# A change to a kernel

A Trainium2 kernel in raw Bass. Each change is traced through the code before it is run; then its result is given, and at the end why.

## The inputs

The reference program's inputs, by name, type and shape:

~~~text
x: float32 [4, 512, 256]
ctx_1024: float32 [4, 512, 256]
L0_ffn_rms_w: float32 [256]
L0_ffn_gate_w: float32 [8, 256]
L0_ffn_W1: float32 [8, 256, 1024]
L0_ffn_b1: float32 [8, 1024]
L0_ffn_W2: float32 [8, 1024, 256]
L0_ffn_b2: float32 [8, 256]
L1_xattn_Wq: float32 [256, 256]
L1_xattn_bq: float32 [256]
L1_xattn_Wk: float32 [256, 256]
L1_xattn_bk: float32 [256]
L1_xattn_Wv: float32 [256, 256]
L1_xattn_bv: float32 [256]
L1_xattn_Wo: float32 [256, 256]
L1_xattn_bo: float32 [256]
L1_ffn_gate_w: float32 [256, 8]
L1_ffn_w1: float32 [8, 256, 1024]
L1_ffn_w2: float32 [8, 1024, 256]
~~~

## The kernel

This version passes the check below. Parts that the changes do not touch are left out, as marked.

~~~python
from contextlib import ExitStack
import concourse.bass as bass
from concourse import mybir
ALU = mybir.AluOpType
ACT = mybir.ActivationFunctionType
AX = mybir.AxisListType
F32 = mybir.dt.float32
F32R = mybir.dt.float32r
BF16 = mybir.dt.bfloat16
I32 = mybir.dt.int32
U32 = mybir.dt.uint32
P = 128
B, T, D = 4, 512, 256
H, HD = 16, 16
E, F = 8, 1024
NT = B * T // P
TB = T // P
DC = D // P
FC = F // P
HG = 4
NG = H // HG
SLOTS = B * NG
STEPS = SLOTS * TB
VW = 32
PAIR = 2
HALF_P = P // 2
QK_ROWS = 3 * HD
BIAS_ROWS = 4
MAX_ROWS = 2 * PAIR
AHEAD = 8
SEL_TILES = B * T // P + E - 1
# ... lines 32 to 38 left out
        self.eng, self.sem, self.n = eng, sem, 0
# ... lines 40 to 55 left out
    for _ in range(3):
# ... lines 57 to 59 left out
class Memory:
# ... lines 61 to 67 stand in the diff
        for n in range(n_pieces.get(job[0], 1)):
            pieces.setdefault((t, pos), []).append((job, n))
            if n + 1 < n_pieces.get(job[0], 1):
                t, pos = (t, 1) if pos == 0 else (t + 1, 0)
        ended.setdefault((t, pos), []).append(job)
    for s in range(SLOTS):
        put(("m", s), 4 * s - 4)
    if layer == 0:
        first = [("q", 0), ("q", 1)]
        q_at = {i: (-6, -4)[i % 2] if i < 4 else 16 * (i // 2) - (26, 22)[i % 2] for i in range(2, 2 * B)}
# ... lines 78 to 91 stand in the diff
        for b in range(B):
# ... lines 93 to 99 left out
    steps = range(-AHEAD, STEPS + 12)
    index = {}
    for job in first + [job for t in steps for pos in range(2) for job, n in pieces.get((t, pos), []) if n == 0]:
        index[job] = len(index)
# ... lines 104 to 109 left out
        for half in range(2):
# ... lines 111 to 115 left out
def attention(nc, m, layer, dram):
    first, pieces, ended, steps, index, q_at = attention_schedule(layer)
# ... lines 118 to 120 left out
    M_ROWS = QK_ROWS + n_bias
    S_ROWS = M_ROWS + MAX_ROWS
    NV = 2 if layer == 0 else B
    with ExitStack() as ctx:
        def sb(name, shape, dt):
            return ctx.enter_context(nc.sbuf_tensor(f"a{layer}_{name}", shape, dt))
        def sem(name):
            return m.ctx.enter_context(nc.semaphore(f"a{layer}_{name}"))
        ka = sb("ka", [P, 2, NG, PAIR, T], F32R)
# ... lines 130 to 138 stand in the diff
        neg_max = sb("neg_max", [P, 2, TB, 2, 2, PAIR], F32R)
# ... lines 140 to 145 left out
        rstd = sb("rstd", [P, NT], F32)
# ... lines 147 to 152 stand in the diff
            sin_t = sb("sin_t", [P, T], F32)
            turn_a = sb("turn_a", [P, 2, DC, 2 * P], F32)
# ... lines 155 to 177 stand in the diff
        xn_ready = sem("xn_ready")
        misc_full = sem("misc_full")
        misc_free = sem("misc_free")
# ... lines 181 to 186 left out
        v_ready = sem("v_ready")
        pv_done = sem("pv_done")
# ... lines 189 to 191 left out
        pool_chain = sem("pool_chain")
# ... lines 193 to 200 stand in the diff
        channels = "(c p) t -> p c t"
# ... lines 202 to 207 stand in the diff
        def store_keys(eng, b):
            for r, part in enumerate((0, 0, 1)):
                eng.dma_start(k_scr[b, r].rearrange(channels, p=P), kst[:, part].bitcast(F32)).then_inc(k_stored if b else k_first, 16)
# ... lines 211 to 219 left out
        def split_keys(eng, chain, b):
            keys_free(eng, b)
            chain.link(eng.tensor_copy(kst[:, 0], kf[:]))
            eng.tensor_tensor(kst[:, 1], kf[:], kst[:, 0].bitcast(F32), ALU.subtract).then_inc(k_ready, 1)
        def rotated_keys(eng, chain, b):
            eng.wait_ge(ctx_in[b % 2], 16 * n_ctx * (b // 2 + 1))
            if b:
                eng.wait_ge(k_ready, b)
            eng.tensor_tensor(kf[:], ctx_t[:, b % 2], cos_t[:].unsqueeze(1).to_broadcast([P, DC, T]), ALU.mult)
            eng.tensor_tensor(kf2[:, 0], ctx_t[:, b % 2, 1], sin_t[:], ALU.mult)
            chain.link(eng.tensor_tensor(kf2[:, 1], ctx_t[:, b % 2, 0], sin_t[:], ALU.mult))
            eng.tensor_tensor(kf[:, 0], kf[:, 0], kf2[:, 0], ALU.subtract)
            chain.link(eng.tensor_tensor(kf[:, 1], kf[:, 1], kf2[:, 1], ALU.add))
            split_keys(eng, chain, b)
        def split_queries(eng, chain, i):
# ... lines 235 to 249 left out
            eng.tensor_tensor(qst[:, j, 1], q, qst[:, j, 0].bitcast(F32), ALU.subtract).then_inc(q_ready, 1)
        with nc.Block() as block:
# ... lines 252 to 288 stand in the diff
                    if b >= 2:
                        sp.wait_ge(st_full, 8 * (s - 2 * NG + 1))
                    for par in range(2):
                        rows = slice(par * HALF_P + M_ROWS, par * HALF_P + S_ROWS)
                        sp.dma_start(qa[rows, b % 2, g].bitcast(F32),
                                     max_t[MAX_ROWS * par:MAX_ROWS * (par + 1), s % 2].bitcast(F32).unsqueeze(1).to_broadcast([MAX_ROWS, PAIR, T])).then_inc(max_in[s % 2], 16)
                if layer == 0:
# ... lines 296 to 299 left out
                    sp.dma_start(sin_t[:], dram["sin_t"]).then_inc(consts_in, 16)
                    sp.dma_start(ctx_v[:, 0], dram["ctx"][0].rearrange("p (j d) -> p j d", j=TB)).then_inc(ctx_in[0], 16)
                    for b in range(1, B):
                        load_x(b)
# ... lines 304 to 329 stand in the diff
                        for part in range(2):
# ... lines 331 to 336 left out
            def _(pool):
# ... lines 338 to 352 left out
                def queries(i):
                    split_queries(pool, chain, i)
                    if i >= 2:
# ... lines 356 to 394 stand in the diff
                            if t == max(16 * b - 33, -AHEAD):
# ... lines 396 to 398 left out
                    for pos in range(2):
# ... lines 400 to 409 stand in the diff
                                pool.wait_ge(misc_free, index[job] + 1)
                                xs = x[:, TB * b:TB * (b + 1), g * HG * HD:(g + 1) * HG * HD]
                                pool.tensor_tensor(xs, xs, att[:, s % 2], ALU.add).then_inc(att_added, 1)
                    if layer == 1:
# ... lines 414 to 419 stand in the diff
            def _(pe):
                def job_m(job, n):
# ... lines 422 to 427 left out
                def job_o(job, n):
                    s = job[1]
                    pe.wait_ge(out_copied, s + 1)
                    for qt in range(TB):
                        ins = pe.transpose(misc[:, qt * P:(qt + 1) * P], out_sb[:, s % 2, qt * P:(qt + 1) * P], m.ident[:])
# ... lines 433 to 461 stand in the diff
                    for qt in range(TB):
                        ins = pe.transpose(misc[:, qt * P:(qt + 1) * P], att[:, qt, c * P:(c + 1) * P], m.ident[:])
                    return ins
                def job_a(job, jj):
                    _, b, half = job
                    qt = 2 * half + jj
                    pe.wait_ge(misc_free, index["at", b, 1] + 1)
# ... lines 469 to 479 stand in the diff
                        ins.then_inc(misc_full, 1)
                def take_unit(kind, n):
                    at = place[kind, n]
# ... lines 483 to 486 left out
                def maxima_scores(n):
# ... lines 488 to 490 left out
                    p, qt = w // TB, w % TB
# ... lines 492 to 498 stand in the diff
                        ins = pe.matmul(to[:, par], qa[rows, b % 2, g, p, qt * P:(qt + 1) * P], ka[rows, b % 2, g, p], start=True, stop=True)
# ... lines 500 to 513 left out
                def weigh(t, half):
# ... lines 515 to 518 left out
                    cols = slice(half * T // 2, (half + 1) * T // 2)
# ... lines 520 to 526 stand in the diff
                                pe.wait_ge(out_copied, s)
# ... lines 528 to 530 left out
                    if half == 1:
# ... lines 532 to 541 stand in the diff
                        scores(2 * t + half)
# ... lines 543 to 547 left out
            def _(act):
                def act_job(job):
                    if job[0] in ("o", "a"):
                        return
                    act.wait_ge(misc_full, index[job] + 1)
                    if job[0] == "m":
                        s = job[1]
                        if s >= 2:
# ... lines 556 to 588 stand in the diff
                        k = 2 * i + j
                        to, of = xn[:, i % 2, j], x[:, k]
                        if layer == 0:
# ... lines 592 to 605 stand in the diff
                            normed(i)
# ... lines 607 to 622 left out
            def _(dve):
                chain = Counter(dve, dve_chain)
                def added(b):
                    dve.wait_ge(x_in[b], 16)
                    y = probs[:].rearrange("p a h t -> p (a h t)")
                    for i in range(TB * b, TB * (b + 1)):
                        ins = dve.scalar_tensor_tensor(x[:, i], y[:, D * i:D * (i + 1)], m.score[:, i:i + 1], x[:, i], ALU.mult, ALU.add)
                    chain.link(ins)
                def tile_stats(b0, b1):
                    tiles = range(TB * b0, TB * b1)
                    cols = slice(TB * b0, TB * b1)
                    for i in tiles:
                        if layer == 0:
                            dve.wait_ge(x_in[i // TB], 16)
                        ins = dve.bn_stats(stats[:, i], x[:, i])
                    chain.link(ins)
                    for i in tiles:
                        ins = dve.bn_aggr(mv[:, i], stats[:, i])
                    chain.link(ins)
                    rsqrt(dve, chain, rstd[:, cols], mv[:, cols, 1], [z[:, cols] for z in tmp], 1.0, LN_EPS)
                    dve.scalar_tensor_tensor(neg_mean[:, cols], mv[:, cols, 0], -1.0, rstd[:, cols], ALU.mult, ALU.mult).then_inc(stats_done, 1)
# ... lines 644 to 683 left out
                if layer == 0:
                    dve.wait_ge(consts_in, 16 * n_const)
# ... lines 686 to 700 stand in the diff
        def sem(name):
            return m.ctx.enter_context(nc.semaphore(f"e0_{name}"))
        x = m.x
        xn = sb("xn", [P, NT, D], F32)
        xnt = sb("xnt", [P, 4, DC, 2, P], F32)
# ... lines 706 to 709 left out
        steps = sb("steps", [P, NT], F32)
        before = sb("before", [P, E, E], F32)
# ... lines 712 to 744 left out
        high = sb("high", [P, SEL_TILES], F32)
# ... lines 746 to 750 left out
        xs = sb("xs", [P, 2, D], F32)
# ... lines 752 to 757 stand in the diff
        xl_ready = sem("xl_ready")
        xt_full = sem("xt_full")
        xt_copied = sem("xt_copied")
# ... lines 761 to 777 left out
# ... lines 778 to 783 stand in the diff
        with nc.Block() as block:
            @block.sync
            def _(sp):
                for dst, src in consts:
                    sp.dma_start(dst[:], dram[src]).then_inc(consts_in, 16)
# ... lines 789 to 794 stand in the diff
# ... lines 795 to 799 left out
# ... lines 800 to 805 stand in the diff
            def _(pool):
# ... lines 807 to 816 left out
                for n in range(n_tiles):
                    gather(n + 2)
                    pool.wait_ge(y_copied, n + 1)
# ... lines 820 to 830 stand in the diff
                        act.wait_ge(w2_in[k], 16 * it + 16)
                        wait_from(act, y_full, n - 1)
                        for half in range(2):
                            act.wait_ge(h_full, 2 * n + half + 1)
# ... lines 835 to 841 left out
            def _(pe):
# ... lines 843 to 849 stand in the diff
                        if r >= 4:
                            pe.wait_ge(xt_copied, r - 3)
# ... lines 852 to 859 left out
                    pe.wait_ge(xt_copied, r - 1)
                    for j in range(2):
                        i = 2 * (r - 2) + j
# ... lines 863 to 870 stand in the diff
                              onehot_b[:, i:i + 1].to_broadcast([P, NT - 1 - i, E]), start=(i == 0), stop=False, skip_group_check=True)
                pe.matmul(m.ps_misc[:, 0:NT * E], upper_b[:], flat, start=False, stop=True, skip_group_check=True)
# ... lines 873 to 879 stand in the diff
                ins.then_inc(table_full, 1)
                def turn(k):
# ... lines 882 to 888 stand in the diff
                def turn_of_loop(it, ks=range(2)):
                    for k in ks:
# ... lines 891 to 906 left out
                        for fc in range(FC):
                            if fc % 4 == 0:
                                pe.wait_ge(hid_ready, 8 * n + 4 + fc)
                            ins = pe.matmul(m.ps_max[:, k, 0:D], hid[:, k, fc], wts[:, k, w1_cols + fc * D:w1_cols + (fc + 1) * D], start=(fc == 0), stop=(fc == FC - 1))
# ... lines 911 to 916 stand in the diff
# ... lines 917 to 997 left out
def moe_top_k(nc, m, dram):
    with ExitStack() as ctx:
        def sb(name, shape, dt):
            return ctx.enter_context(nc.sbuf_tensor(f"e1_{name}", shape, dt))
        def sem(name):
            return m.ctx.enter_context(nc.semaphore(f"e1_{name}"))
# ... lines 1004 to 1009 left out
        xn = sb("xn", [P, NT, D], F32)
        xnt = sb("xnt", [P, 4, 2, DC, P], F32)
# ... lines 1012 to 1023 left out
        rows = sb("rows", [PICKS, 2, T // 2], F32)
# ... lines 1025 to 1028 left out
        first = sb("first", [P, NE], F32)
# ... lines 1030 to 1040 left out
        consts_in = sem("consts_in")
# ... lines 1042 to 1046 left out
        xt_copied = sem("xt_copied")
# ... lines 1048 to 1077 left out
        with nc.Block() as block:
# ... lines 1079 to 1162 left out
                def keep_awake(n):
                    for _ in range(n):
                        pe.matmul(m.ps_st[:, 3, 0:P], m.ident[:], m.ident[:], start=True, stop=True)
# ... lines 1166 to 1235 left out
            def _(dve):
# ... lines 1237 to 1312 left out
                for b in range(B):
# ... lines 1314 to 1317 left out
                    dve.tensor_tensor(x[:, TB * b:TB * (b + 1)], x[:, TB * b:TB * (b + 1)], half_b[:, b % 2], ALU.add).then_inc(out_ready, 1)
# ... lines 1319 to 1324 stand in the diff
    m.ps_ring = ctx.enter_context(nc.psum_tensor("ps_ring", [P, 6, 512], F32))
    m.ps_max = m.ps_ring[:, 0:2]
    m.ps_st = m.ps_ring[:, 2:6]
    m.ps_out = ctx.enter_context(nc.psum_tensor("ps_out", [P, 512], F32))
    m.ps_misc = ctx.enter_context(nc.psum_tensor("ps_misc", [P, 512], F32))
    m.ident_in = ctx.enter_context(nc.semaphore("ident_in"))
    for name, shape in (("q_scr", (B, 3, D, T)), ("k_scr", (B, 3, D, T)),
                        ("ys", (B * T + SEL_TILES * P, D)), ("xl", (B * T, D)), ("acc", (B * T, D))):
        dram[name] = nc.dram_tensor(f"scratch_{name}", shape, F32).ap()
# ... lines 1334 to 1337 left out
        _, stages = setup(nc, ctx, dram)
# ... lines 1339 to 1351 left out
    bias = (scaled[:, None] * np.arange(T, dtype=f)[None]).reshape(NG, PAIR, 2, T).transpose(2, 0, 1, 3).astype(f)
# ... lines 1353 to 1374 left out
def laid_out(np, i):
    chunks = lambda w: np.ascontiguousarray(w.reshape(DC, P, -1).transpose(1, 0, 2))
    ctx = np.asarray(i["ctx_1024"])
    turned = np.arange(D).reshape(H // 2, 2, HD).transpose(2, 1, 0).reshape(D)
    ctx_t = ctx.transpose(0, 2, 1)[:, turned].reshape(B, DC, P, T).transpose(0, 2, 1, 3).reshape(B, P, DC * T)
    tiled = lambda a: np.ascontiguousarray(a.reshape(B, TB, P, D).transpose(0, 2, 1, 3).reshape(B, P, TB * D))
    rep = lambda v: np.ascontiguousarray(np.broadcast_to(v, (P, v.shape[-1])))
# ... lines 1382 to 1387 left out
    return {
# ... lines 1389 to 1392 left out
# ... lines 1393 to 1399 stand in the diff
def kernel(**inputs):
# ... lines 1401 to 1405 left out
    arrays, dram = {}, {}
    for name, a in {**laid_out(np, inputs), **shape_constants(np)}.items():
        arrays[f"in_{name}"] = a
        dram[name] = nc.dram_tensor(f"in_{name}", a.shape, _mybir.dt.from_np(a.dtype), kind="ExternalInput").ap()
    dram["out"] = nc.dram_tensor("out_x", (B, T, D), F32, kind="ExternalOutput").ap()
    program(nc, dram)
    return run(nc, [arrays], core_ids=[0]).results[0]["out_x"]
~~~

## The check

Each version is built for the chip and then run in the instruction-level simulator with its race detector on. The run must end, and the outputs must be finite and agree with the reference within bounds. A version can fail by a data race, a semaphore race, a deadlock, NaN or inf, wrong values, a read of memory that it has not written, or a refusal by the build. The simulator fills memory that was never written with NaN and refuses most reads of bytes that still belong to an earlier tile.

## Change 1, to the kernel above

~~~diff
--- before.py
+++ after.py
@@ -61,7 +61,7 @@
     pass
 def attention_schedule(layer):
     pieces, ended = {}, {}
-    n_pieces = {"k": 2, "v": 2, "a": 2}
+    n_pieces = {"a": 2}
     if layer == 1:
         n_pieces["q"] = 2
     def put(job, t, pos=1):
@@ -78,14 +78,11 @@
         for i, t in q_at.items():
             put(("q", i), t)
     else:
-        first = [("k", 0, 0), ("k", 0, 1), ("v", 0, 0), ("v", 0, 1), ("k", 1, 0), ("k", 1, 1)]
-        first += [("qt", 0), ("qt", 1), ("q", 0), ("q", 1), ("v", 1, 0), ("v", 1, 1), ("k", 2, 0), ("k", 2, 1)]
+        first = [("qt", 0), ("qt", 1), ("q", 0), ("q", 1)]
         q_at = {i: (-7, -5)[i % 2] if i < 4 else 16 * (i // 2) - (30, 26)[i % 2] for i in range(2, 2 * B)}
         for i, t in q_at.items():
             put(("qt", i), t)
             put(("q", i), t + 1, 0)
-        for n, job in enumerate((("v", 2, 0), ("v", 2, 1), ("k", 3, 0), ("k", 3, 1), ("v", 3, 0), ("v", 3, 1))):
-            put(job, (-2, 1, 5, 9, 10, 13)[n], 0)
     for s in range(SLOTS):
         put(("o", s), 4 * s + 7)
     if layer == 1:
@@ -130,9 +127,6 @@
         qa = sb("qa", [P, 2, NG, PAIR, T], F32R)
         probs = sb("probs", [P, 3, HG, T], F32)
         vaug = sb("vaug", [P, NV, TB, H, VW], F32)
-        ctx_t = sb("ctx_t", [P, 2, DC, T], F32)
-        kf = sb("kf", [P, DC, T], F32)
-        kst = sb("kst", [P, 2, DC, T], F32R)
         qx = sb("qx", [P, 2, DC, 2 * P], F32)
         qst = sb("qst", [P, 2, 2, DC, 2 * P], F32R)
         xn = sb("xn", [P, 2, 2, D], F32)
@@ -147,6 +141,9 @@
         neg_mean = sb("neg_mean", [P, NT], F32)
         tmp = [sb(f"tmp{i}", [P, NT], F32) for i in range(2)]
         if layer == 0:
+            ctx_t = sb("ctx_t", [P, 2, DC, T], F32)
+            kf = sb("kf", [P, DC, T], F32)
+            kst = sb("kst", [P, 2, DC, T], F32R)
             ctx_v = sb("ctx_v", [P, 2, TB, D], F32)
             kf2 = sb("kf2", [P, DC, T], F32)
             cos_t = sb("cos_t", [P, T], F32)
@@ -155,23 +152,28 @@
             turn_b = sb("turn_b", [P, 2, DC, 2 * P], F32)
             att = sb("att", [P, 2, TB, HG * HD], F32)
         else:
-            wq, wk, wv, wo = (sb(f"w{c}", [P, DC, D], F32) for c in "qkvo")
-            bqk = sb("bqk", [P, 2, DC], F32)
-            bv = sb("bv", [P, D], F32)
-            bo = sb("bo", [P, D], F32)
+            wq, wv, wo, bqk, ctx_t = m.wq, m.wv, m.wo, m.bqk, m.ctx_t
+            bo = sb("bo_all", [P, D], F32)
+            exp_first = sb("exp_first", [P, 1], F32)
             xnt = sb("xnt", [P, 2, DC, 2 * P], F32)
             att = sb("att", [P, TB, D], F32)
             att_t = sb("att_t", [P, DC, T], F32)
         x_in = [sem(f"x_in{b}") for b in range(B)]
-        consts_in = sem("consts_in")
+        if layer == 0:
+            consts_in = sem("consts_in")
+            ctx_in = [sem(f"ctx_in{i}") for i in range(2)]
+            k_ready = sem("k_ready")
+            k_first = sem("k_first")
+            k_stored = sem("k_stored")
+        else:
+            k_loaded = [[sem(f"k_loaded{i}{part}") for part in range(2)] for i in range(2)]
+            v_full = sem("v_full")
+            bo_full = sem("bo_full")
+            bo_ready = sem("bo_ready")
         rows_in = sem("rows_in")
-        ctx_in = [sem(f"ctx_in{i}") for i in range(2)]
         vaug_set = sem("vaug_set")
-        k_ready = sem("k_ready")
         q_ready = sem("q_ready")
-        k_first = sem("k_first")
         q_first = sem("q_first")
-        k_stored = sem("k_stored")
         q_stored = [sem(f"q_stored{i}") for i in range(2)]
         loaded = [sem(f"loaded{i}") for i in range(2)]
         stats_done = sem("stats_done")
@@ -193,8 +195,8 @@
         x = m.x
         misc = m.ps_misc
         ring = m.ps_ring
-        n_const = 2 if layer == 0 else 7
-        n_ctx = 2 if layer == 0 else 1
+        n_const = 2
+        n_ctx = 2
         n_rows = 6 if layer == 0 else 2
         k_scr = dram["k_scr"]
         q_scr = dram["q_scr"]
@@ -202,6 +204,8 @@
         def unit(kind, n):
             r = 2 * (place[kind, n] % 3)
             return ring[:, r:r + 2]
+        def bank(job):
+            return ring[:, index[job]] if layer == 1 and job in first else misc
         def groups(b, part):
             cut = 1 if b == 0 else 2
             return (0, cut) if part == 0 else (cut, NG)
@@ -252,37 +256,44 @@
             @block.sync
             def _(sp):
                 def load_ctx(b):
-                    if layer == 0 and b >= 2:
+                    if b >= 2:
                         sp.wait_ge(k_ready, b - 1)
                         sp.wait_ge(v_ready, b - 1)
-                    if layer == 1 and b >= 2:
-                        sp.wait_ge(misc_free, index["v", b - 2, 1] + 1)
                     sp.dma_start(ctx_t[:, b % 2], dram["ctx_t"][b].rearrange("p (c t) -> p c t", c=DC)).then_inc(ctx_in[b % 2], 16)
-                    if layer == 0:
-                        sp.dma_start(ctx_v[:, b % 2], dram["ctx"][b].rearrange("p (j d) -> p j d", j=TB)).then_inc(ctx_in[b % 2], 16)
+                    sp.dma_start(ctx_v[:, b % 2], dram["ctx"][b].rearrange("p (j d) -> p j d", j=TB)).then_inc(ctx_in[b % 2], 16)
                 def load_x(b):
                     sp.dma_start(x[:, TB * b:TB * (b + 1)], dram["x"][b].rearrange("p (j d) -> p j d", j=TB)).then_inc(x_in[b], 16)
                 def load_y(b):
                     y = probs[:].rearrange("p a h t -> p (a h t)")[:, TB * D * b:TB * D * (b + 1)].rearrange("p (j d) -> p j d", j=TB)
                     sp.dma_start(y, dram["ys"][T * b:T * (b + 1)].rearrange("(j p) d -> p j d", p=P)).then_inc(x_in[b], 16)
+                def rows_in_place(dst, scr, b, part, par):
+                    g0, g1 = groups(b, part)
+                    rows = slice(par * HALF_P, par * HALF_P + QK_ROWS)
+                    cols = slice((par * HG * PAIR + PAIR * g0) * T, (par * HG * PAIR + PAIR * g1) * T)
+                    return sp.dma_start(dst[rows, b % 2, g0:g1].rearrange("r g p t -> r (g p t)").bitcast(F32),
+                                        scr[b].rearrange("r (d h) t -> (r d) (h t)", d=HD)[:, cols])
+                def load_keys(b, part):
+                    for par in range(2):
+                        rows_in_place(ka, k_scr, b, part, par).then_inc(k_loaded[b % 2][part], 16)
                 def load(b, part):
                     if part == 0:
                         if b == 0:
-                            sp.wait_ge(k_first, 48)
+                            if layer == 0:
+                                sp.wait_ge(k_first, 48)
                             sp.wait_ge(q_first, 96)
                         else:
-                            sp.wait_ge(k_stored, 48 * b)
+                            if layer == 0:
+                                sp.wait_ge(k_stored, 48 * b)
                             for j in range(2):
                                 sp.wait_ge(q_stored[j], 48 * b)
                         if b >= 2:
                             sp.wait_ge(st_full, 8 * NG * (b - 1))
-                    g0, g1 = groups(b, part)
+                    if layer == 1 and b >= 2:
+                        load_keys(b, part)
                     for par in range(2):
-                        rows = slice(par * HALF_P, par * HALF_P + QK_ROWS)
-                        cols = slice((par * HG * PAIR + PAIR * g0) * T, (par * HG * PAIR + PAIR * g1) * T)
-                        for dst, scr in ((qa, q_scr), (ka, k_scr)):
-                            sp.dma_start(dst[rows, b % 2, g0:g1].rearrange("r g p t -> r (g p t)").bitcast(F32),
-                                         scr[b].rearrange("r (d h) t -> (r d) (h t)", d=HD)[:, cols]).then_inc(loaded[part], 16)
+                        rows_in_place(qa, q_scr, b, part, par).then_inc(loaded[part], 16)
+                        if layer == 0:
+                            rows_in_place(ka, k_scr, b, part, par).then_inc(loaded[part], 16)
                 def load_max(s):
                     b, g = s // NG, s % NG
                     sp.wait_ge(misc_free, index["m", s] + 1)
@@ -304,26 +315,23 @@
                     load_ctx(1)
                 else:
                     load_y(0)
-                    load_ctx(0)
-                    for dst, src in ((wk, "wk"), (bqk, "bqk"), (wv, "wv"), (bv, "bv"), (wq, "wq")):
-                        sp.dma_start(dst[:], dram[src]).then_inc(consts_in, 16)
-                    load_ctx(1)
-                    for b in range(1, B):
-                        load_y(b)
-                    for dst, src in ((wo, "wo"), (bo, "bo")):
-                        sp.dma_start(dst[:], dram[src]).then_inc(consts_in, 16)
-                sp.wait_ge(k_ready, 1)
-                store_keys(sp, 0)
+                    load_y(1)
+                    load_keys(0, 0)
+                    load_y(2)
+                    load_y(3)
+                    load_keys(0, 1)
+                if layer == 0:
+                    sp.wait_ge(k_ready, 1)
+                    store_keys(sp, 0)
                 sp.wait_ge(q_ready, 2)
                 for i in range(2):
                     store_queries(sp, i)
-                if layer == 1:
-                    load_ctx(2)
                 for part in range(2):
                     load(0, part)
+                if layer == 1:
+                    for part in range(2):
+                        load_keys(1, part)
                 for t in steps:
-                    if layer == 1 and t == steps[0]:
-                        load_ctx(3)
                     for b in range(1, B):
                         if layer == 0 and b >= 2 and t == 16 * b - 38:
                             load_ctx(b)
@@ -356,39 +364,20 @@
                         pool.wait_ge(q_ready, i + 1)
                         store_queries(pool, i)
                 def keys(b):
-                    if layer == 0:
-                        rotated_keys(pool, chain, b)
-                    else:
-                        pool.wait_ge(misc_free, index["k", b, 1] + 1)
-                        split_keys(pool, chain, b)
+                    rotated_keys(pool, chain, b)
                     if b:
                         pool.wait_ge(k_ready, b + 1)
                         store_keys(pool, b)
                 def values(b):
-                    if layer == 0:
-                        if b >= 2:
-                            pool.wait_ge(pv_done, 16 * (b - 1))
-                        pool.wait_ge(vaug_set, 1)
-                        pool.wait_ge(ctx_in[b % 2], 16 * n_ctx * (b // 2 + 1))
-                        pool.tensor_copy(vaug[:, b % 2, :, :, 0:HD], ctx_v[:, b % 2].rearrange("p j (h d) -> p j h d", d=HD)).then_inc(v_ready, 1)
-                        return
-                    pool.wait_ge(misc_free, index["v", b, 1] + 1)
-                    for j in range(TB):
-                        v = vaug[:, b, j, :, 0:HD]
-                        ins = pool.tensor_tensor(v, v, bv[:].rearrange("p (h d) -> p h d", d=HD), ALU.add)
-                    ins.then_inc(v_ready, 1)
-                pool.wait_ge(consts_in, 16 * n_const)
+                    if b >= 2:
+                        pool.wait_ge(pv_done, 16 * (b - 1))
+                    pool.wait_ge(vaug_set, 1)
+                    pool.wait_ge(ctx_in[b % 2], 16 * n_ctx * (b // 2 + 1))
+                    pool.tensor_copy(vaug[:, b % 2, :, :, 0:HD], ctx_v[:, b % 2].rearrange("p j (h d) -> p j h d", d=HD)).then_inc(v_ready, 1)
                 if layer == 0:
+                    pool.wait_ge(consts_in, 16 * n_const)
                     queries(0)
                     values(0)
-                else:
-                    keys(0)
-                    values(0)
-                    keys(1)
-                    queries(0)
-                    queries(1)
-                    values(1)
-                    keys(2)
                 for t in steps:
                     if layer == 0:
                         for b in range(1, B):
@@ -400,10 +389,6 @@
                         for job in ended.get((t, pos), []):
                             if job[0] == "q":
                                 queries(job[1])
-                            if job[0] == "k" and job[2] == 1:
-                                keys(job[1])
-                            if job[0] == "v" and job[2] == 1:
-                                values(job[1])
                             if job[0] == "o" and layer == 0:
                                 s = job[1]
                                 b, g = s // NG, s % NG
@@ -414,6 +399,7 @@
                         for b in range(B):
                             if t == max(16 * b - 12, -2):
                                 pool.wait_ge(xn_ready, 4 * (b + 1))
+                                pool.wait_ge(bo_ready, 1)
                                 xs = x[:, TB * b:TB * (b + 1)]
                                 pool.tensor_tensor(xs, xs, bo[:].unsqueeze(1).to_broadcast([P, TB, D]), ALU.add).then_inc(att_added, 1)
             @block.tensor
@@ -433,29 +419,35 @@
                     return ins
                 def job_xt(job, n):
                     i = job[1]
+                    to = bank(job)
                     pe.wait_ge(xn_ready, 2 * (i + 1))
                     for c in range(DC):
                         for j in range(2):
-                            ins = pe.transpose(misc[:, (2 * c + j) * P:(2 * c + j + 1) * P], xn[:, i % 2, j, c * P:(c + 1) * P], m.ident[:])
+                            ins = pe.transpose(to[:, (2 * c + j) * P:(2 * c + j + 1) * P], xn[:, i % 2, j, c * P:(c + 1) * P], m.ident[:])
                     return ins
                 def job_q1(job, o):
                     i = job[1]
                     if o == 0:
                         pe.wait_ge(misc_free, index["qt", i] + 1)
                     for c in range(DC):
-                        ins = pe.matmul(misc[:, 2 * o * P:2 * (o + 1) * P], wq[:, c, o * P:(o + 1) * P], xnt[:, i % 2, c], start=(c == 0), stop=(c == DC - 1))
+                        ins = pe.matmul(bank(job)[:, 2 * o * P:2 * (o + 1) * P], wq[:, c, o * P:(o + 1) * P], xnt[:, i % 2, c], start=(c == 0), stop=(c == DC - 1))
                     return ins
-                def job_k(job, c):
-                    _, b, o = job
-                    pe.wait_ge(ctx_in[b % 2], 16 * (b // 2 + 1))
-                    return pe.matmul(misc[:], wk[:, c, o * P:(o + 1) * P], ctx_t[:, b % 2, c], start=(c == 0), stop=(c == DC - 1))
-                def job_v(job, jj):
-                    _, b, half = job
-                    pe.wait_ge(ctx_in[b % 2], 16 * (b // 2 + 1))
-                    j = 2 * half + jj
+                def values(n):
+                    b, half = n // 2, n % 2
+                    if n >= 2:
+                        pe.wait_ge(v_ready, n - 1)
+                    for jj in range(2):
+                        j = 2 * half + jj
+                        for c in range(DC):
+                            ins = pe.matmul(ring[:, 4 + n % 2, jj * D:(jj + 1) * D], ctx_t[:, b, c, j * P:(j + 1) * P], wv[:, c], start=(c == 0), stop=(c == DC - 1))
+                    ins.then_inc(v_full, 1)
+                def bias_out():
                     for c in range(DC):
-                        ins = pe.matmul(misc[:, jj * D:(jj + 1) * D], ctx_t[:, b % 2, c, j * P:(j + 1) * P], wv[:, c], start=(c == 0), stop=(c == DC - 1))
-                    return ins
+                        ins = pe.matmul(m.ps_out[:, 0:D], m.bv_t[:, c:c + 1].to_broadcast([P, P]), wo[:, c], start=(c == 0), stop=(c == DC - 1))
+                    ins.then_inc(bo_full, 1)
+                def keep_awake(n):
+                    for _ in range(n):
+                        pe.matmul(m.ps_out[:, D:D + P], m.ident[:], m.ident[:], start=True, stop=True)
                 def job_at(job, n):
                     _, b, c = job
                     pe.wait_ge(misc_free, index["o", NG * b + NG - 1] + 1)
@@ -469,11 +461,11 @@
                     for c in range(DC):
                         ins = pe.matmul(misc[:, jj * D:(jj + 1) * D], att_t[:, c, qt * P:(qt + 1) * P], wo[:, c], start=(c == 0), stop=(c == DC - 1))
                     return ins
-                run = {"m": job_m, "o": job_o, "k": job_k, "v": job_v, "at": job_at, "a": job_a,
+                run = {"m": job_m, "o": job_o, "at": job_at, "a": job_a,
                        "q": job_xt if layer == 0 else job_q1, "qt": job_xt}
-                last_piece = {"k": 1, "v": 1, "a": 1, "q": layer}
+                last_piece = {"a": 1, "q": layer}
                 def piece(job, n):
-                    if n == 0 and index[job]:
+                    if n == 0 and index[job] and not (layer == 1 and job in first):
                         pe.wait_ge(misc_free, index[job])
                     ins = run[job[0]](job, n)
                     if n == last_piece.get(job[0], 0):
@@ -492,7 +484,11 @@
                     b, g = s // NG, s % NG
                     for part in range(2):
                         if w == 0 and g == groups(b, part)[0]:
-                            pe.wait_ge(loaded[part], 64 * (b + 1))
+                            if layer == 0:
+                                pe.wait_ge(loaded[part], 64 * (b + 1))
+                            else:
+                                pe.wait_ge(loaded[part], 32 * (b + 1))
+                                pe.wait_ge(k_loaded[b % 2][part], 32 * (b // 2 + 1))
                     to = take_unit("m", n)
                     for par in range(2):
                         rows = slice(par * HALF_P, par * HALF_P + M_ROWS)
@@ -520,7 +516,7 @@
                     if half == 0:
                         pe.wait_ge(exp_done, 2 * t + 2)
                         if kc == 0:
-                            pe.wait_ge(v_ready, b + 1)
+                            pe.wait_ge(v_ready, b + 1 if layer == 0 else 2 * (b + 1))
                             if layer == 1:
                                 pe.wait_ge(vaug_set, 1)
                             if s:
@@ -532,10 +528,20 @@
                         ins.then_inc(pv_done, 1)
                 pe.wait_ge(m.ident_in, 16)
                 if layer == 1:
-                    pe.wait_ge(consts_in, 16 * n_const)
+                    pe.wait_ge(m.a1_consts_in, 80)
+                    for n in range(4):
+                        values(n)
                 for job in first:
                     for n in range(last_piece.get(job[0], 0) + 1):
                         piece(job, n)
+                if layer == 1:
+                    for n in range(4, 2 * B):
+                        values(n)
+                    bias_out()
+                    keep_awake(24)
+                    pe.wait_ge(misc_free, len(first))
+                    pe.wait_ge(v_ready, 2 * B)
+                    pe.wait_ge(bo_ready, 1)
                 pe.wait_ge(rows_in, 16 * n_rows)
                 for t in steps:
                     for half in range(2):
@@ -556,33 +562,26 @@
                             act.wait_ge(max_in[s % 2], 32 * (s // 2))
                         nc.scalar.copy(max_t[:, s % 2], misc[0:2 * MAX_ROWS]).then_inc(misc_free, 1)
                     elif job[0] == "qt":
-                        nc.scalar.copy(xnt[:, job[1] % 2], misc[:].rearrange("p (c t) -> p c t", c=DC)).then_inc(misc_free, 1)
+                        nc.scalar.copy(xnt[:, job[1] % 2], bank(job)[:].rearrange("p (c t) -> p c t", c=DC)).then_inc(misc_free, 1)
                     elif job[0] == "q":
                         i = job[1]
                         if i >= 2:
                             act.wait_ge(q_ready, max(i - 1, 2))
-                        src = misc[:].rearrange("p (c t) -> p c t", c=DC)
+                        src = bank(job)[:].rearrange("p (c t) -> p c t", c=DC)
                         if layer == 0:
                             nc.scalar.copy(qx[:, i % 2], src).then_inc(misc_free, 1)
                         else:
+                            to = qst[:, i, 0] if i < 2 else qx[:, i % 2]
                             for o in range(DC):
-                                ins = nc.scalar.activation(qx[:, i % 2, o], src[:, o], ACT.Identity, bias=bqk[:, 0, o:o + 1])
+                                ins = nc.scalar.activation(to[:, o], src[:, o], ACT.Identity, bias=bqk[:, 0, o:o + 1])
                             ins.then_inc(misc_free, 1)
-                    elif job[0] == "k":
-                        _, b, o = job
-                        if b:
-                            act.wait_ge(k_ready, b)
-                        nc.scalar.activation(kf[:, o], misc[:], ACT.Identity, bias=bqk[:, 1, o:o + 1]).then_inc(misc_free, 1)
-                    elif job[0] == "v":
-                        _, b, half = job
-                        nc.scalar.copy(vaug[:, b, 2 * half:2 * half + 2, :, 0:HD], misc[:].rearrange("p (j h d) -> p j h d", j=2, d=HD)).then_inc(misc_free, 1)
                     elif job[0] == "at":
                         _, b, c = job
                         if b:
                             act.wait_ge(misc_full, index["a", b - 1, 1] + 1)
                         nc.scalar.copy(att_t[:, c], misc[:]).then_inc(misc_free, 1)
                 def normed(i):
-                    act.wait_ge(stats_done, 1 if i < 2 else 2)
+                    act.wait_ge(stats_done, (1 if i < 2 else 2) if layer == 0 else min(i // 2 + 1, 3))
                     if i >= 2:
                         act.wait_ge(misc_full, index[norm_kind, i - 2] + 1)
                     for j in range(2):
@@ -592,14 +591,24 @@
                             to = to.rearrange("p (d e h) -> p h e d", e=2, d=HD)
                             of = of.rearrange("p (h e d) -> p h e d", e=2, d=HD)
                         nc.scalar.activation(to, of, ACT.Identity, bias=neg_mean[:, k:k + 1], scale=rstd[:, k:k + 1]).then_inc(xn_ready, 1)
+                def values(n):
+                    b, half = n // 2, n % 2
+                    act.wait_ge(v_full, n + 1)
+                    nc.scalar.copy(vaug[:, b, 2 * half:2 * half + 2, :, 0:HD], ring[:, 4 + n % 2].rearrange("p (j h d) -> p j h d", j=2, d=HD)).then_inc(v_ready, 1)
                 if layer == 1:
-                    act.wait_ge(consts_in, 16 * n_const)
+                    nc.scalar.activation(exp_first[:], m.ident[:, 0:1], ACT.Exp)
+                    act.wait_ge(m.a1_consts_in, 80)
                     act.wait_ge(vaug_set, 1)
+                    for n in range(4):
+                        values(n)
                 for job in first:
                     if job == (norm_kind, 0):
                         normed(0)
                         normed(1)
                     act_job(job)
+                if layer == 1:
+                    for n in range(4, 2 * B):
+                        values(n)
                 for t in steps:
                     for i in range(2, 2 * B):
                         if t == max(q_at[i] - 3, steps[0]):
@@ -686,15 +695,33 @@
                     rotated_keys(dve, chain, 0)
                     split_queries(dve, chain, 1)
                 else:
-                    for b in range(1, B):
+                    added(1)
+                    tile_stats(1, 2)
+                    for i in range(2):
+                        dve.wait_ge(misc_free, index["q", i] + 1)
+                        for o in range(DC):
+                            ins = dve.scalar_tensor_tensor(qst[:, i, 1, o], bank(("q", i))[:, 2 * o * P:2 * (o + 1) * P], bqk[:, 0, o:o + 1], qst[:, i, 0, o].bitcast(F32), ALU.add, ALU.subtract)
+                        ins.then_inc(q_ready, 1)
+                    for b in range(2, B):
                         added(b)
-                tile_stats(1, B)
+                    dve.wait_ge(bo_full, 1)
+                    dve.tensor_tensor(bo[:], m.ps_out[:, 0:D], m.bo[:], ALU.add).then_inc(bo_ready, 1)
+                tile_stats(1 if layer == 0 else 2, B)
                 for t in steps:
                     for half in range(2):
                         maxima(2 * (t + AHEAD) + half)
                         for job in ended.get((t, half), []):
                             dve_job(job)
+    if layer == 1:
+        m.between.close()
 def moe_top1(nc, m, dram):
+    def kept(name, shape, dt):
+        return m.between.enter_context(nc.sbuf_tensor(f"a1_{name}", shape, dt))
+    m.ctx_t = kept("ctx_t", [P, B, DC, T], F32)
+    m.wq, m.wv, m.wo = (kept(f"w{c}", [P, DC, D], F32) for c in "qvo")
+    m.bqk = kept("bqk", [P, 2, DC], F32)
+    m.bv_t = kept("bv_t", [P, DC], F32)
+    m.bo = kept("bo", [P, D], F32)
     with ExitStack() as ctx:
         def sb(name, shape, dt):
             return ctx.enter_context(nc.sbuf_tensor(f"e0_{name}", shape, dt))
@@ -752,6 +779,10 @@
         xst = sb("xst", [P, 2, DC, P], F32)
         hid = sb("hid", [P, 2, FC, P], F32)
         ys = sb("ys", [P, 2, D], F32)
+        wk = sb("wk", [P, DC, D], F32)
+        minus = sb("minus", [P, P], F32R)
+        kst = sb("kst", [P, B, 2, DC, T], F32R)
+        silu_first = sb("silu_first", [P, 1], F32)
         consts_in = sem("consts_in")
         xl_stored = sem("xl_stored")
         stats_done = sem("stats_done")
@@ -778,6 +809,21 @@
         y_copied = sem("y_copied")
         y_stored = [sem(f"y_stored{i}") for i in range(2)]
         dve_chain = sem("dve_chain")
+        wk_in = sem("wk_in")
+        ctx_in = [sem(f"ctx_in{b}") for b in range(B)]
+        m.a1_consts_in = sem("a1_consts_in")
+        m.k_stored = sem("k_stored")
+        k_full = sem("k_full")
+        k_high = sem("k_high")
+        k_rest = sem("k_rest")
+        k_low = sem("k_low")
+        N_KEYS = B * DC
+        def key_bank(u):
+            return m.ps_max[:, u] if u < 2 else m.ps_st[:, (u - 2) % 3]
+        def store_keys(eng, b):
+            eng.wait_ge(k_low, DC * (b + 1))
+            for r, part in enumerate((0, 0, 1)):
+                eng.dma_start(dram["k_scr"][b, r].rearrange("(c p) t -> p c t", p=P), kst[:, b, part].bitcast(F32)).then_inc(m.k_stored, 16)
         consts = ((rms_t, "rms_t"), (gate, "gate0"), (upper, "upper"), (tie, "tie"), (steps, "steps"), (before, "before"), (tile_no, "tile_no"), (lane_no, "lane_no"), (place, "place"))
         w1_cols = DC * F
         n_tiles = SEL_TILES
@@ -789,6 +835,8 @@
                 for b in range(B):
                     sp.wait_ge(xl_ready, TB * (b + 1))
                     sp.dma_start(dram["xl"][T * b:T * (b + 1)].rearrange("(j p) d -> p j d", p=P), xn[:, TB * b:TB * (b + 1)]).then_inc(xl_stored, 16)
+                for b in range(2):
+                    store_keys(sp, b)
                 sp.wait_ge(routed, 1)
                 def turn_of_loop(i, ks=range(2)):
                     for k in ks:
@@ -800,6 +848,7 @@
                         sp.dma_start(wts[:, k, w1_cols:], dram["w0"][bass.ds(e, 1), :, w1_cols:].rearrange("a p f -> (a p) f")).then_inc(w2_in[k], 16)
                 turns(sp, n_tiles // 2, turn_of_loop)
                 turn_of_loop(n_tiles // 2, range(1))
+                sp.wait_ge(m.k_stored, 48 * B)
                 for k in range(2):
                     sp.wait_ge(y_stored[k], 16 * ((n_tiles + 1 - k) // 2))
             @block.gpsimd
@@ -820,11 +869,47 @@
                     pool.indirect_dma_start(dram["ys"], bass.IndirectOffsetOnAxis(to_row[:, n:n + 1], 0), ys[:, n % 2], None).then_inc(y_stored[n % 2], 16)
             @block.scalar
             def _(act):
+                def load_ctx(b):
+                    act.dma_start(m.ctx_t[:, b], dram["ctx_t"][b].rearrange("p (c t) -> p c t", c=DC)).then_inc(ctx_in[b], 16)
+                def high(u):
+                    act.wait_ge(k_full, u + 1)
+                    nc.scalar.activation(kst[:, u // DC, 0, u % DC], key_bank(u), ACT.Identity, bias=m.bqk[:, 1, u % DC:u % DC + 1]).then_inc(k_high, 1)
+                def low(u):
+                    act.wait_ge(k_rest, u + 1)
+                    nc.scalar.activation(kst[:, u // DC, 1, u % DC], key_bank(u), ACT.Identity, bias=m.bqk[:, 1, u % DC:u % DC + 1]).then_inc(k_low, 1)
+                load_ctx(0)
+                act.dma_start(wk[:], dram["wk"]).then_inc(wk_in, 16)
+                act.dma_start(m.bqk[:], dram["bqk"]).then_inc(wk_in, 16)
+                nc.scalar.activation(minus[:], m.ident[:], ACT.Identity, scale=-1.0)
+                for b in range(1, B):
+                    load_ctx(b)
+                for dst, src in ((m.wv, "wv"), (m.wq, "wq"), (m.bv_t, "bv_t"), (m.wo, "wo"), (m.bo, "bo")):
+                    act.dma_start(dst[:], dram[src]).then_inc(m.a1_consts_in, 16)
                 for i in range(NT):
-                    act.wait_ge(stats_done, 1)
+                    if i == 0:
+                        act.wait_ge(stats_done, 1)
                     nc.scalar.activation(xn[:, i], x[:, i], ACT.Identity, bias=neg_mean[:, i:i + 1], scale=rstd[:, i:i + 1]).then_inc(xl_ready, 1)
+                    if i == 3:
+                        act.wait_ge(wk_in, 32)
+                        high(0)
+                    if i == 5:
+                        high(1)
+                low(0)
+                low(1)
+                high(2)
                 act.wait_ge(max_off, 1)
                 nc.scalar.activation(prob[:], work[:], ACT.Exp).then_inc(exp_done, 1)
+                high(3)
+                low(2)
+                low(3)
+                high(4)
+                for u in range(5, N_KEYS):
+                    high(u)
+                    low(u - 1)
+                low(N_KEYS - 1)
+                for b in range(2, B):
+                    store_keys(act, b)
+                nc.scalar.activation(silu_first[:], m.ident[:, 0:1], ACT.Silu)
                 def turn_of_loop(it, ks=range(2)):
                     for k in ks:
                         n = it * 2 + k
@@ -843,7 +928,22 @@
                 def keep_awake(n):
                     for _ in range(n):
                         pe.matmul(m.ps_st[:, 3, 0:P], m.ident[:], m.ident[:], start=True, stop=True)
-                keep_awake(48)
+                def keys(u):
+                    b, o = u // DC, u % DC
+                    if o == 0:
+                        pe.wait_ge(ctx_in[b], 16)
+                    if u >= 5:
+                        pe.wait_ge(k_low, u - 2)
+                    for c in range(DC):
+                        ins = pe.matmul(key_bank(u), wk[:, c, o * P:(o + 1) * P], m.ctx_t[:, b, c], start=(c == 0), stop=False, skip_group_check=True)
+                    ins.then_inc(k_full, 1)
+                def keys_rest(u):
+                    pe.wait_ge(k_high, u + 1)
+                    pe.matmul(key_bank(u), minus[:], kst[:, u // DC, 0, u % DC], start=False, stop=True, skip_group_check=True).then_inc(k_rest, 1)
+                keep_awake(20)
+                pe.wait_ge(wk_in, 32)
+                keys(0)
+                keys(1)
                 for r in range(NT // 2 + 2):
                     if r < NT // 2:
                         pe.wait_ge(xl_ready, 2 * r + 2)
@@ -863,8 +963,14 @@
                         for c in range(DC):
                             ins = pe.matmul(m.ps_out[:, i * E:(i + 1) * E], xnt[:, (r - 2) % 4, c, j], gate[:, c], start=(c == 0), stop=(c == DC - 1))
                     ins.then_inc(logits_full, 1)
-                keep_awake(20)
+                keys_rest(0)
+                keys_rest(1)
+                pe.wait_ge(xt_copied, NT // 2)
+                keys(2)
+                keys(3)
+                keys_rest(2)
                 pe.wait_ge(onehot_ready, 1)
+                pe.wait_ge(k_low, 2)
                 flat = onehot_b[:].rearrange("p n e -> p (n e)")
                 for i in range(NT - 1):
                     pe.matmul(m.ps_misc[:, (i + 1) * E:NT * E].rearrange("p (n e) -> p n e", e=E), ones_b[:],
@@ -873,7 +979,11 @@
                 for i in range(NT):
                     ins = pe.matmul(m.ps_max[:, 0, 0:E], ones_b[:], onehot_b[:, i], start=(i == 0), stop=(i == NT - 1))
                 ins.then_inc(ranks_full, 1)
-                keep_awake(30)
+                keys_rest(3)
+                keys(4)
+                for u in range(5, N_KEYS):
+                    keys(u)
+                    keys_rest(u - 1)
                 pe.wait_ge(places_ready, 1)
                 for i in range(NT):
                     ins = pe.matmul(m.ps_max[:, 1, 0:2 * SEL_TILES], in_lane[:, i], numbers_b[:, i].rearrange("p a n -> p (a n)"), start=(i == 0), stop=(i == NT - 1))
@@ -882,7 +992,9 @@
                     for c in range(DC):
                         ins = pe.transpose(m.ps_misc[:, c * P:(c + 1) * P], xs[:, k, c * P:(c + 1) * P], m.ident[:])
                     return ins
+                keys_rest(N_KEYS - 1)
                 keep_awake(28)
+                pe.wait_ge(k_low, N_KEYS)
                 pe.wait_ge(xs_in[0], 16)
                 ins = turn(0)
                 ins.then_inc(xst_full, 1)
@@ -911,6 +1023,7 @@
                         ins.then_inc(y_full, 1)
                 turns(pe, n_tiles // 2, turn_of_loop)
                 turn_of_loop(n_tiles // 2, range(1))
+                keep_awake(16)
             @block.vector
             def _(dve):
                 chain = Counter(dve, dve_chain)
@@ -1319,6 +1432,7 @@
 def setup(nc, ctx, dram):
     m = Memory()
     m.ctx = ctx
+    m.between = ctx.enter_context(ExitStack())
     m.x = ctx.enter_context(nc.sbuf_tensor("x_res", [P, NT, D], F32))
     m.ident = ctx.enter_context(nc.sbuf_tensor("ident", [P, P], F32))
     m.score = ctx.enter_context(nc.sbuf_tensor("score", [P, NT], F32))
@@ -1393,7 +1507,7 @@
         "wq": chunks(np.asarray(i["L1_xattn_Wq"]).T[:, turned]), "wk": chunks(np.asarray(i["L1_xattn_Wk"]).T[turned][:, turned]),
         "wv": chunks(np.asarray(i["L1_xattn_Wv"]).T[turned]), "wo": chunks(np.asarray(i["L1_xattn_Wo"]).T),
         "bqk": np.ascontiguousarray(np.stack([np.asarray(i["L1_xattn_bq"])[turned].reshape(DC, P).T, np.asarray(i["L1_xattn_bk"])[turned].reshape(DC, P).T], axis=1)),
-        "bv": rep(np.asarray(i["L1_xattn_bv"])), "bo": rep(np.asarray(i["L1_xattn_bo"])),
+        "bv_t": np.ascontiguousarray(np.asarray(i["L1_xattn_bv"]).reshape(DC, P).T), "bo": rep(np.asarray(i["L1_xattn_bo"])),
         "gate1": chunks(np.asarray(i["L1_ffn_gate_w"])),
         "w1": np.ascontiguousarray(np.concatenate(experts(np.asarray(i["L1_ffn_w1"]), np.asarray(i["L1_ffn_w2"])), axis=2)),
     }
~~~

### Trace

1. Hunks in order.
 - Schedule: `k` and `v` jobs leave layer 1. `first` becomes qt0, qt1, q0, q1.
 - Tensors: `ctx_t`, `kf`, `kst` become layer 0 only. Layer 1 takes `m.wq`, `m.wv`, `m.wo`, `m.bqk`, `m.ctx_t`, plus `bo_all` and `exp_first`.
 - Semaphores: `k_loaded`, `v_full`, `bo_full`, `bo_ready` are new; the key semaphores become layer 0 only.
 - `bank(job)` gives ring banks 0 to 3 to the first jobs.
 - Sync: `load_keys`, `rows_in_place`, new counts.
 - Pool: layer 1 keys and values leave; a `bo_ready` wait comes in.
 - PE: `values` in ring banks 4 and 5, `bias_out` and `keep_awake` in `ps_out`.
 - ACT and DVE: values copies, direct `qst` writes, the `bo` sum.
 - `moe_top1`: kept tensors, layer 1 keys, `k_scr` stores, weight loads.
 - Setup and layout: `m.between`, `bv_t`.

2. Lifetimes. The kept tensors enter `m.between` before the e0 stack. The e0 stack closes, the a1 stack opens and closes, then `m.between.close()` runs outside the attention `with`. That nesting is last in, first out. `a1_bo` and `a1_bo_all` are distinct names.

3. Space. Kept bytes per partition: 16384 for `ctx_t`, 3 x 2048 for weights, 16 + 8 + 1024, so 23576. Layer 1 attention drops about 30 KiB (`ctx_t` 8192, `kf` 4096, `kst` 8192, four weights 8192, two biases 2048), so it shrinks. The e0 phase gains those 23576 plus `kst` 32768, `wk` 2048, `minus` 512 and 4. Its visible large users are `x_res` 16 KiB, `xn` 16 KiB, `xnt` 8 KiB, `wts` about 32 KiB and `hid` 8 KiB, so the visible total is near 145 KiB. The rest is not printed; nothing visible approaches the limit.

4. e0 key banks. u=0,1 use `ps_max` 0,1; u=2,3,4 use `ps_st` 0,1,2; u=5 reuses `ps_st` 0. `keys(5)` waits `k_low >= 3`, which is `low(2)`, the last reader of that bank. `keys(7)` waits 5, which is `low(4)`. `keys(2)` follows `xt_copied >= 8`, so the transposes have been copied out. The count matmuls in `ps_max[:, 0]` follow `k_low >= 2`. Filler goes to `ps_st` 3, which `(u - 2) % 3` never names.

5. Can those e0 waits form a cycle? ACT `high(0)` needs `k_full` 1, issued before the transposes. `low(0)` and `low(1)` need `k_rest` 2, issued after logits and before `onehot_ready`. `high(2)` needs `keys(2)`, also before it. ACT then reaches `exp_done`. First trip: PE `keys(5)` needs `low(2)`, whose `k_rest` 3 was already issued; `keys_rest(4)` needs `high(4)`, whose `k_full` 5 was issued. Last: `keys_rest(7)` needs `high(7)`, whose `keys(7)` precedes it. No cycle.

6. Accumulation in e0: `keys` starts with `start=(c == 0)`, and `keys_rest` adds `-high` with `start=False` after `k_high`. Nothing starts another group in that bank meanwhile. ACT's second read adds the bias again, giving k + bias - high, the intended low part. `minus` precedes `high` on ACT, so `k_high` covers its write.

7. `k_scr`: SP waits `m.k_stored >= 192` before e0 ends: 3 x 16 x 4 = 192, the full total, so shared increments are harmless. In a1, `k_loaded[b % 2][part]` gets 32 per batch; b=0 needs 32, b=2 needs 64. `load(2, 0)` follows `st_full >= 32` before overwriting slot 0.

8. First jobs in a1. Indices are qt0=0, qt1=1, q0=2, q1=3. ACT writes `qst[:, i, 0]` and increments `misc_free`; DVE waits 3 then 4 before reading ring 2 and 3. Then `q_ready` reaches 2. Could PE overwrite ring 2 first? Its score loop waits `bo_ready`, which DVE increments after those reads; the Trainium skill, "TensorE: Matmul & The Clock Gate", gives VectorE a strict FIFO. Closed, and the same wait orders pool's q2 increment after DVE's two.

9. Values: n=4 waits `v_ready >= 3`, covering the copy of n=2 from the same bank. ACT makes eight increments, and PE asks for 2(b+1), at most 8. Statistics counts are 1, 2, 3 for b=0, b=1, rest, matching `min(i // 2 + 1, 3)` (the b=0 call is left out). The value bias folds into `bo` as bv times Wo, valid since probabilities are normalised.

10. `ps_out` before the score loop. PE issues `bias_out()`, writing `m.ps_out[:, 0:D]` with `ins.then_inc(bo_full, 1)`, then `keep_awake(24)` writing `m.ps_out[:, D:D + P]`. DVE does `dve.wait_ge(bo_full, 1)` and reads `m.ps_out[:, 0:D]`. `ps_out` is [P, 512] F32, 2048 bytes, exactly one bank. Columns 0:256 and 256:384 share it on all four quadrants.

11. Does any line separate them? The PE wait on `bo_ready` stands after `keep_awake(24)`, so it holds back only the score loop. `misc_free` and `v_ready` waits are also later, and neither depends on the DVE read. DVE has no wait for the last filler matmul. So the increment that releases DVE is the same event after which PE streams 24 writes into that bank.

12. Is overlap likely in time? Before `bo_full`, PE runs four more `values` of four fp32 matmuls each plus `bias_out`; DVE has `added(2)` and `added(3)`, eight 256-wide operations. DVE can well be parked at `bo_full`, so its read begins as filler starts. The Trainium skill, "PSUM — Partial Sum Buffer", states that a PE write and a VectorE read of one bank and quadrant collide even at disjoint columns, and asks for guarding by bank. e0 and its own filler use a separate bank; this one does not.

13. Weighing: e0 keys, loads, first jobs and lifetimes close on printed waits. The open place is the `bo` sum against `keep_awake(24)` in `ps_out`. The bytes are disjoint, so values in the simulator would stay right if the bank rule were not checked, but the check counts bank conflicts. The forecast is a PSUM bank conflict in layer 1 attention, before the score loop.

Verdict before the run: it fails with a data race (chance of passing: 27 in 100).

### Result

The version failed with a data race.

~~~text
PsumBankConflict: PSUM bank conflict (core 0): DVE READ(ps_out) and the earlier PE WRITE(ps_out) both use PSUM bank 6, partitions 0-31, and nothing orders them: the earlier instruction is PE instruction #2042 and engine DVE is only synchronized with PE instructions through #2032.
Prior Instruction I-4569 :  PE Matmult out=[dt.float32@ps_out_set+256:[[512, 128], [1, 128]]] in=[dt.float32@ident_set:[[128, 128], [1, 128]], dt.float32@ident_set:[[128, 128], [1, 128]]] start_tensor_calc=True stop_tensor_calc=True tile_size=(128, 128) tile_position=(0, 0) 
Current Instruction I-7068 : DVE TensorTensor wait:S[a1_bo_full]>=1 out=[dt.float32@a1_bo_all_set:[[256, 128], [1, 256]]] in=[dt.float32@ps_out_set:[[512, 128], [1, 256]], dt.float32@a1_bo_set:[[256, 128], [1, 256]]] op=AluOpType.add  update:S[a1_bo_ready]++1
~~~

## Trying a fix

Steps 10 to 13 found this fault: Prior I-4569, PE #2042, is a filler of `keep_awake(24)` at `ps_out_set+256`, and current I-7068 is DVE's `bo` sum, synchronized through #2032 only. The filler needs a bank without readers; `misc` has none then, since layer 1's first jobs use ring banks.

~~~diff
--- before.py
+++ after.py
@@ -448,5 +448,5 @@
                 def keep_awake(n):
                     for _ in range(n):
-                        pe.matmul(m.ps_out[:, D:D + P], m.ident[:], m.ident[:], start=True, stop=True)
+                        pe.matmul(misc[:, 0:P], m.ident[:], m.ident[:], start=True, stop=True)
                 def job_at(job, n):
                     _, b, c = job
~~~

The DVE read of `ps_out` then meets only `bias_out()`, which `bo_full` orders before it, and `weigh` stays behind `bo_ready`. `misc` is next written by PE itself in the score loop, and ACT and DVE read it only after `misc_full` of those jobs. No semaphore count or space total moves. The remaining risk is a second fault later in layer 1 or in the reworked key loads, hidden until now by this early stop. Chance of passing: 84 in 100.

The patched version passed the check.

The run confirms that moving the filler clears the conflict and that no second fault stops the check; the patched version was not run on a chip. The patch cures the fault: the filler no longer touches the bank that DVE reads. It adds no wait, so the filler can still run beside the `bo` sum. It gives up nothing printed. The forecast's claim about DVE reads of `misc` rests on left-out DVE lines. Setting `keep_awake(24)` after the `bo_ready` wait would also separate the two, but would lose that overlap.

## Why change 1 failed

The rule that decides the case is the Trainium skill's, in "PSUM — Partial Sum Buffer": two engines must not use one bank and quadrant at once, even in disjoint columns. Before the change layer 1 used `bo` as the DMA loaded it, and its PE program had neither `bias_out` nor `keep_awake`, so no filler could meet a DVE read in `ps_out`.

On a chip, overlap in time would raise `PSUM_COLLISION` (status 1004) and can corrupt the values read into `bo`, by the same page. Not run on a chip.

The trace in hindsight. The forecast was right, and steps 10 and 11 decided it. Step 3 is false in "two biases 2048": `bo` is still allocated as `bo_all`, so apart from `bqk` only `bv`, 1024 bytes, goes. The named items then give 29696 bytes, 29 KiB, and against the 23576 kept bytes layer 1 still shrinks. Step 12's "DVE can well be parked" is a timing guess that the verdict does not need. Step 3's e0 total and step 9's first statistics count rest partly on left-out lines. The patched version, which differs from the failing one only in the filler's target, settles for the simulator the doubts about e0 keys, space and first jobs.

To carry over. When matmuls, filler included, are added after a matmul whose increment releases a reader on another engine, check that they write another PSUM bank or other quadrants than the ones being read, or that they wait for the read to end; disjoint columns of one bank and quadrant do not separate them.
